# A change to a kernel

A Trainium2 kernel in Tile. Each change is traced through the code before it is run; then its result is given, and at the end why.

## The inputs

From the reference program:

~~~python
kernel_name = 'mk_adj_resnorm_d2_adj_512_70ba11'
def setup_inputs(seed: int = 0):
    np.random.seed(seed)
    _w = jnp.asarray
    def _rec_inputs():
        import jax
        import jax.numpy as jnp
        _gk = jax.random.key(seed)
        x = -0.0005207 + 1.001 * jax.random.normal(jax.random.fold_in(_gk, 1), (64, 256, 512), jnp.float32)
        _a = jax.random.bernoulli(jax.random.fold_in(_gk, 2), 0.0625, (64, 256, 256))
        _a = jnp.logical_or(_a, jnp.eye(256, dtype=bool))
        _af = _a.astype(jnp.float32)
        adj = _af
        _nm = jnp.ones((64, 256), dtype=bool)
        nodemask = _nm
        return x, adj, nodemask
    x, adj, nodemask = _rec_inputs()
    def _L0_gnn_setup():
        import jax, jax.numpy as jnp
        import numpy as np
        N = 4096
        F_IN = 512
        UNITS = 64
        HEADS = 8
        NEG_BIG = -10000000000.0
        key = jax.random.key(seed)
        ks = jax.random.split(key, 7)
        X = jax.random.normal(ks[0], (1, N, F_IN), dtype=jnp.float32)
        A = (jax.random.uniform(ks[1], (1, N, N)) < 0.008).astype(jnp.float32)
        A = jnp.maximum(A, jnp.eye(N, dtype=jnp.float32)[None])
        glorot = lambda k, shp: jax.random.uniform(k, shp, jnp.float32, -1.0, 1.0) * jnp.sqrt(6.0 / (shp[-2] + shp[-1]))
        W = glorot(ks[2], (HEADS, F_IN, UNITS))
        b = jnp.zeros((HEADS, UNITS), dtype=jnp.float32)
        a_self = glorot(ks[3], (HEADS, UNITS, 1))[..., 0]
        a_neigh = glorot(ks[4], (HEADS, UNITS, 1))[..., 0]
        return {'X': X, 'A': A, 'W': W, 'b': b, 'a_self': a_self, 'a_neigh': a_neigh}
    _L0_gnn_all = _L0_gnn_setup()
    _L0_gnn_in = {k: v for k, v in _L0_gnn_all.items() if k in ('W', 'b', 'a_self', 'a_neigh', )}
    del _L0_gnn_all
    def _L1_gnn_setup():
        import jax, jax.numpy as jnp
        import numpy as np
        HEADS = 8
        DIM_HEAD = 64
        LA = 0.33
        LD = 0.33
        LG = 0.33
        key = jax.random.key(seed)
        ks = jax.random.split(key, 6)
        B, N, D = (4, 1024, 512)
        inner = HEADS * DIM_HEAD
        x = jax.random.normal(ks[0], (B, N, D), jnp.float32)
        mask = jax.random.uniform(ks[1], (B, N)) < 0.9
        adjacency_mat = (jax.random.uniform(ks[2], (B, N, N)) < 0.05).astype(jnp.float32)
        distance_mat = jax.random.uniform(ks[3], (B, N, N), jnp.float32) * 5.0
        W_qkv = jax.random.normal(ks[4], (D, inner * 3), jnp.float32) * 0.02
        W_out = jax.random.normal(ks[5], (inner, D), jnp.float32) * 0.02
        b_out = jnp.zeros((D,), jnp.float32)
        return {'x': x, 'mask': mask, 'adjacency_mat': adjacency_mat, 'distance_mat': distance_mat, 'W_qkv': W_qkv, 'W_out': W_out, 'b_out': b_out}
    _L1_gnn_all = _L1_gnn_setup()
    _L1_gnn_in = {k: v for k, v in _L1_gnn_all.items() if k in ('W_qkv', 'W_out', 'b_out', )}
    del _L1_gnn_all
    return {
        "x": x,
        "adj": adj,
        "nodemask": nodemask,
        "L0_gnn_W": _L0_gnn_in["W"],
        "L0_gnn_b": _L0_gnn_in["b"],
        "L0_gnn_a_self": _L0_gnn_in["a_self"],
        "L0_gnn_a_neigh": _L0_gnn_in["a_neigh"],
        "L1_gnn_W_qkv": _L1_gnn_in["W_qkv"],
        "L1_gnn_W_out": _L1_gnn_in["W_out"],
        "L1_gnn_b_out": _L1_gnn_in["b_out"],
    }
~~~

## The kernel

This version passes the check below.

~~~python
from contextlib import ExitStack
import concourse.bass as bass
import concourse.tile as tile
from concourse import mybir
from concourse.masks import make_identity
from concourse._compat import with_exitstack
FT = mybir.dt.float32
U8 = mybir.dt.uint8
AF = mybir.ActivationFunctionType
ALU = mybir.AluOpType
AX = mybir.AxisListType
@with_exitstack
def kernel_body(
    ctx: ExitStack,
    tc: tile.TileContext,
    x: bass.AP,
    adj: bass.AP,
    nodemask: bass.AP,
    w0: bass.AP,
    b0: bass.AP,
    a_self: bass.AP,
    a_neigh: bass.AP,
    w_qkv: bass.AP,
    w_out: bass.AP,
    b_out: bass.AP,
    out: bass.AP,
):
    nc = tc.nc
    P = 128
    NB, N, F = x.shape
    H, _, U = w0.shape
    T = N // P
    C = F // P
    HG = H // 2
    UA = U + 1
    NEG = 1e10
    HIDE = 2.0**100
    TINY = 1e-30
    LA = 0.33
    L_BOTH = 0.33
    EPS = 1e-5
    consts = ctx.enter_context(tc.tile_pool(name="consts", bufs=1))
    io = ctx.enter_context(tc.tile_pool(name="io", bufs=3))
    work = ctx.enter_context(tc.tile_pool(name="work", bufs=2))
    small = ctx.enter_context(tc.tile_pool(name="small", bufs=4))
    dram = ctx.enter_context(
        tc.tile_pool(name="dram", bufs=3, space=bass.MemoryType.DRAM)
    )
    psum = ctx.enter_context(
        tc.tile_pool(name="psum", bufs=2, space=bass.MemoryType.PSUM)
    )
    def ps_tile(shape, name):
        return psum.tile(shape, FT, tag="mm", name=name, bufs=4)
    matmul = nc.tensor.matmul
    def transpose(dst, src):
        nc.tensor.transpose(dst, src, ident[: src.shape[0], : src.shape[0]])
    traced, last = set(), {}
    def in_order():
        new = []
        for ins in reversed(nc.cur_bb.bb.instructions):
            if ins.name in traced:
                break
            traced.add(ins.name)
            new.append(ins)
        for ins in reversed(new):
            if ins.engine in last:
                tc.add_manual_dep(
                    ins,
                    last[ins.engine],
                    mybir.DependencyInfo(
                        mybir.DependencyClass.NoSync, mybir.DependencyReason.DATA
                    ),
                    reason="order of the source",
                )
            last[ins.engine] = ins.name
    X, XB, ADJB, MROW = {}, {}, {}, {}
    B = 32
    Q = P // B
    def load_blocks(dst, src):
        for q in range(Q):
            nc.sync.dma_start(
                dst[q * B : (q + 1) * B],
                src.rearrange("(k r) (c q s) -> q r c k s", r=B, q=Q, s=B)[q],
            )
    def transpose_blocks(dst, src):
        nc.vector.transpose(
            dst.rearrange("p c n -> p (c n)"), src.rearrange("p c k s -> p (c k s)")
        )
    def load(b):
        if b > 0:
            XB[b] = io.tile([P, C, N // B, B], FT, tag="xb", name=f"xb_{b}", bufs=2)
            load_blocks(XB[b], x[b])
        ADJB[b] = io.tile([P, T, N // B, B], FT, tag="adj", name=f"adj_{b}", bufs=2)
        load_blocks(ADJB[b], adj[b])
        MROW[b] = io.tile([P, N], U8, tag="mask", name=f"mask_{b}", bufs=4)
        nc.sync.dma_start(MROW[b], nodemask[b].partition_broadcast(P))
    def load_rows(b):
        X[b] = io.tile([P, T, F], FT, tag="x", name=f"x_{b}", bufs=2)
        nc.sync.dma_start(X[b], x[b].rearrange("(t p) f -> p t f", p=P))
    load_rows(0)
    w0_sb = consts.tile([P, C, H, U], FT, name="w0_sb")
    a_bc = consts.tile([P, 2, F], FT, name="a_bc")
    mask_sb = io.tile([NB, N], U8, tag="mask", name="mask_sb", bufs=4)
    for c in range(C):
        nc.sync.dma_start(
            w0_sb[:, c], w0[:, c * P : (c + 1) * P, :].rearrange("h p u -> p h u")
        )
        if c == 0:
            nc.sync.dma_start(mask_sb, nodemask)
            for k, a in enumerate((a_self, a_neigh)):
                nc.sync.dma_start(
                    a_bc[:, k], a.rearrange("h u -> (h u)").partition_broadcast(P)
                )
    b0_bc = consts.tile([P, F], FT, name="b0_bc")
    nc.sync.dma_start(b0_bc, b0.rearrange("h u -> (h u)").partition_broadcast(P))
    load(0)
    if NB > 1:
        load(1)
    wqkv_sb = consts.tile([P, C, 3, H, U], FT, name="wqkv_sb")
    bo_bc = consts.tile([P, F], FT, name="bo_bc")
    wo_sb = consts.tile([P, C, F], FT, name="wo_sb")
    ident = consts.tile([P, P], FT, name="ident")
    make_identity(nc, ident)
    eps = consts.tile([P, 1], FT, name="eps")
    nc.vector.memset(eps, EPS)
    neg = consts.tile([P, 1], FT, name="neg")
    nc.vector.memset(neg, -NEG)
    ones = consts.tile([P, P // 4], FT, name="ones")
    nc.vector.memset(ones, 1.0 / LA)
    mhalf = consts.tile([P, T], FT, name="mhalf")
    nc.vector.memset(mhalf, -0.5)
    maskf = work.tile([NB, N], FT, tag="adjT", name="maskf", bufs=1)
    nc.vector.tensor_copy(maskf, mask_sb)
    pm = ps_tile([P, T, NB], "pm")
    for t in range(T):
        transpose(pm[:, t, :], maskf[:, t * P : (t + 1) * P])
    hide = consts.tile([P, T, NB], FT, name="hide")
    nc.vector.tensor_scalar(hide, pm, -1.0, HIDE, op0=ALU.add, op1=ALU.mult)
    m33 = consts.tile([P, T, NB], FT, name="m33")
    nc.vector.tensor_scalar_mul(m33, pm, L_BOTH)
    maskz = work.tile([NB, N], FT, tag="far", name="maskz", bufs=1)
    nc.vector.transpose(maskz, maskf)
    rowmask = consts.tile([P, NB // B, N // B, B], FT, name="rowmask")
    for g in range(NB // B):
        for k in range(Q):
            nc.sync.dma_start(
                rowmask[k * B : (k + 1) * B, g].rearrange("p i b -> p (i b)"),
                maskz[g * B : (g + 1) * B, :],
            )
    def load_weights1():
        for s in range(3):
            for c in range(C):
                nc.sync.dma_start(
                    wqkv_sb[:, c, s],
                    w_qkv[c * P : (c + 1) * P, :].rearrange(
                        "p (h s u) -> p s h u", s=3, u=U
                    )[:, s],
                )
        nc.sync.dma_start(bo_bc, b_out.partition_broadcast(P))
        nc.sync.dma_start(wo_sb, w_out.rearrange("(c p) f -> p c f", p=P))
        for c in range(C):
            nc.vector.tensor_scalar_mul(wqkv_sb[:, c, 0], wqkv_sb[:, c, 0], U**-0.5)
    def weighted(g, t, weights, v, b, what):
        av = ps_tile([P, HG, UA], f"av_{what}_{b}_{g}_{t}")
        for k in range(HG):
            h = g * HG + k
            for j in range(T):
                matmul(
                    av[:, k, :],
                    weights[h][:, j, t * P : (t + 1) * P],
                    v[:, j, h, :],
                    start=(j == 0),
                    stop=(j == T - 1),
                )
        return av
    def layernorm(dst, src, b, what):
        mv = small.tile([P, T, 2], FT, tag="mv", name=f"mv_{what}_{b}")
        for t in range(T):
            st = small.tile([P, 6], FT, tag="st", name=f"st_{what}_{b}_{t}")
            nc.vector.bn_stats(st, src[:, t, :])
            nc.vector.bn_aggr(mv[:, t, :], st)
        rstd = small.tile([P, T], FT, tag="rstd", name=f"rstd_{what}_{b}")
        nc.gpsimd.tensor_scalar_add(rstd, mv[:, :, 1], EPS)
        nc.gpsimd.tensor_tensor(rstd, rstd, mhalf, op=ALU.pow)
        def apply():
            shift = small.tile([P, T], FT, tag="shift", name=f"shift_{what}_{b}")
            nc.vector.scalar_tensor_tensor(
                shift, mv[:, :, 0], -1.0, rstd, op0=ALU.mult, op1=ALU.mult
            )
            for t in range(T):
                nc.scalar.activation(
                    dst[:, t, :],
                    src[:, t, :],
                    AF.Identity,
                    bias=shift[:, t : t + 1],
                    scale=rstd[:, t : t + 1],
                )
        return apply
    V0, GB, CCOL, AT, CT = {}, {}, {}, {}, {}
    def proj0(b):
        xT = work.tile([P, C, N], FT, tag="xT", name=f"xT_{b}")
        feat = work.tile([P, T, H, U], FT, tag="feat", name=f"feat_{b}", bufs=1)
        V0[b] = work.tile([P, T, H, UA], FT, tag="v0", name=f"v0_{b}", bufs=1)
        GB[b] = work.tile([P, H, N + 1], FT, tag="gb", name=f"gb_{b}", bufs=1)
        ecol = small.tile([P, T, 2, H], FT, tag="ecol", name=f"ecol_{b}", bufs=2)
        CCOL[b] = small.tile([P, T, H], FT, tag="ccol", name=f"ccol_{b}", bufs=2)
        wcol = small.tile([P, T, H], FT, tag="wcol", name=f"wcol_{b}", bufs=2)
        pa = work.tile([P, T, N], FT, tag="adjT", name=f"adjT_{b}", bufs=1)
        def adjacency():
            AT[b] = work.tile([P, T, N], FT, tag="at", name=f"at_{b}", bufs=1)
            CT[b] = work.tile([P, T, N], FT, tag="ct", name=f"ct_{b}", bufs=3)
            far = work.tile([P, T, N], FT, tag="far", name=f"far_{b}", bufs=1)
            nc.scalar.activation(far, pa, AF.Exp, scale=-1.0)
            nc.scalar.activation(AT[b], pa, AF.Exp, bias=neg, scale=NEG)
            nc.vector.tensor_add(CT[b], pa, far)
            mrow = small.tile([P, N], FT, tag="mf", name=f"mf_{b}", bufs=1)
            nc.gpsimd.tensor_copy(mrow, MROW[b])
            for j in range(T):
                nc.vector.scalar_tensor_tensor(
                    CT[b][:, j, :],
                    CT[b][:, j, :],
                    m33[:, j, b : b + 1],
                    mrow,
                    op0=ALU.mult,
                    op1=ALU.mult,
                )
            even = work.tile([P, N], FT, tag="far", name=f"even_{b}", bufs=1)
            nc.gpsimd.tensor_scalar(
                even, mrow, -LA / N, LA / N, op0=ALU.mult, op1=ALU.add
            )
            for j in range(T):
                nc.gpsimd.tensor_add(CT[b][:, j, :], CT[b][:, j, :], even)
        def from_rows():
            for t in range(T):
                pt = ps_tile([P, C, P], f"pt_{b}_{t}")
                for c in range(C):
                    transpose(pt[:, c, :], X[b][:, t, c * P : (c + 1) * P])
                nc.scalar.copy(xT[:, :, t * P : (t + 1) * P], pt)
        def rows():
            pr = ps_tile([H, 2, N], f"pr_{b}")
            for s in range(2):
                for t in range(T):
                    transpose(pr[:, s, t * P : (t + 1) * P], ecol[:, t, s, :])
            grow = small.tile([H, N + 1], FT, tag="grow", name=f"grow_{b}", bufs=1)
            nb = small.tile([H, 1], FT, tag="nb", name=f"nb_{b}", bufs=2)
            nc.vector.tensor_reduce(grow[:, N : N + 1], pr[:, 1, :], AX.X, ALU.max)
            nc.vector.tensor_scalar_mul(nb, grow[:, N : N + 1], -0.8)
            nc.scalar.activation(
                grow[:, :N], pr[:, 0, :], AF.Exp, bias=nb, scale=-0.8
            )
            nc.vector.tensor_scalar(
                grow[:, :N], grow[:, :N], 1.0, TINY, op0=ALU.min, op1=ALU.max
            )
            gs = dram.tile([H, N + 1], FT, tag="gs", name=f"gs_{b}")
            nc.sync.dma_start(gs, grow)
            nc.sync.dma_start(
                GB[b].rearrange("p h n -> p (h n)"),
                gs.rearrange("h n -> (h n)").partition_broadcast(P),
            )
        def columns():
            nd = small.tile([P, T, H], FT, tag="nd", name=f"nd_{b}", bufs=2)
            nc.vector.tensor_sub(
                nd,
                ecol[:, :, 1, :],
                GB[b][:, :, N].unsqueeze(1).to_broadcast([P, T, H]),
            )
            nc.scalar.activation(CCOL[b], nd, AF.Exp, scale=0.8)
            nc.scalar.activation(wcol, nd, AF.Exp, scale=0.2)
        def features(t):
            pf = ps_tile([P, F], f"pf_{b}_{t}")
            for c in range(C):
                matmul(
                    pf,
                    xT[:, c, t * P : (t + 1) * P],
                    w0_sb[:, c].rearrange("p h u -> p (h u)"),
                    start=(c == 0),
                    stop=(c == C - 1),
                )
            nc.vector.tensor_add(feat[:, t].rearrange("p h u -> p (h u)"), pf, b0_bc)
            prod = work.tile([P, 2, F], FT, tag="prod", name=f"prod_{b}_{t}", bufs=1)
            nc.vector.tensor_mul(prod, pf.unsqueeze(1).to_broadcast([P, 2, F]), a_bc)
            nc.vector.tensor_reduce(
                ecol[:, t],
                prod.rearrange("p s (h u) -> p s h u", u=U),
                AX.X,
                ALU.add,
            )
        def scaled(t):
            nc.gpsimd.tensor_mul(
                V0[b][:, t, :, :U],
                feat[:, t],
                wcol[:, t, :].unsqueeze(2).to_broadcast([P, H, U]),
            )
            nc.gpsimd.tensor_copy(V0[b][:, t, :, U], wcol[:, t, :])
        return dict(
            xT=lambda: transpose_blocks(xT, XB[b]),
            xT_rows=from_rows,
            aT=lambda: transpose_blocks(pa, ADJB[b]),
            rows=rows,
            columns=columns,
            adjacency=adjacency,
            features=features,
            scaled=scaled,
        )
    X1, NORM = {}, {}
    def attend0(b):
        o = work.tile([P, T, F], FT, tag="o", name=f"o0_{b}", bufs=1)
        pT = {}
        def weights(h):
            pT[h] = work.tile([P, T, N], FT, tag="pT", name=f"pT_{b}_{h}", bufs=8)
            for j in range(T):
                nc.vector.scalar_tensor_tensor(
                    pT[h][:, j, :],
                    GB[b][:, h, :N],
                    CCOL[b][:, j, h : h + 1],
                    AT[b][:, j, :],
                    op0=ALU.max,
                    op1=ALU.mult,
                )
        def values(g, t):
            av = weighted(g, t, pT, V0[b], b, "h0")
            rec = small.tile([P, HG], FT, tag="rec", name=f"rec0_{b}_{g}_{t}")
            nc.vector.reciprocal(rec, av[:, :, U])
            s = slice(g * HG * U, (g + 1) * HG * U)
            nc.vector.tensor_mul(
                o[:, t, s].rearrange("p (h u) -> p h u", u=U),
                av[:, :, :U],
                rec.unsqueeze(2).to_broadcast([P, HG, U]),
            )
        def end():
            X1[b] = io.tile([P, T, F], FT, tag="x1", name=f"x1_{b}", bufs=3)
            for t in range(T):
                nc.vector.scalar_tensor_tensor(
                    o[:, t, :], o[:, t, :], 0.0, X[b][:, t, :], op0=ALU.max, op1=ALU.add
                )
            NORM["l0", b] = layernorm(X1[b], o, b, "l0")
            X.pop(b)
        return dict(
            weights=weights, values=values, end=end, norm=lambda: NORM.pop(("l0", b))()
        )
    QK, V1 = {}, {}
    def proj1(b):
        hT = work.tile([P, C, N], FT, tag="xT", name=f"hT_{b}")
        QK[b] = work.tile([P, HG, 2, N], FT, tag="qk", name=f"qk_{b}", bufs=1)
        V1[b] = work.tile([P, T, H, U], FT, tag="v1", name=f"v1_{b}")
        hb = io.tile([P, C, N // B, B], FT, tag="hb", name=f"hb_{b}", bufs=1)
        hs = dram.tile([N, F], FT, tag="hs", name=f"hs_{b}")
        def rows_to_blocks():
            nc.sync.dma_start(hs.rearrange("(t p) f -> p t f", p=P), X1[b])
            load_blocks(hb, hs)
        def qk(g):
            pq = ps_tile([P, 2, N], f"pq_{b}_{g}")
            for s in range(2):
                for c in range(C):
                    matmul(
                        pq[:, s, :],
                        wqkv_sb[:, c, s, 2 * g : 2 * g + 2, :].rearrange(
                            "p h u -> p (h u)"
                        ),
                        hT[:, c, :],
                        start=(c == 0),
                        stop=(c == C - 1),
                    )
            nc.scalar.copy(QK[b][:, g], pq)
        def values(t):
            pv = ps_tile([P, F], f"pv_{b}_{t}")
            for c in range(C):
                matmul(
                    pv,
                    hT[:, c, t * P : (t + 1) * P],
                    wqkv_sb[:, c, 2].rearrange("p h u -> p (h u)"),
                    start=(c == 0),
                    stop=(c == C - 1),
                )
            nc.scalar.copy(V1[b][:, t].rearrange("p h u -> p (h u)"), pv)
        return dict(
            blocks=rows_to_blocks,
            hT=lambda: transpose_blocks(hT, hb),
            qk=qk,
            values=values,
        )
    PROBS, REC = {}, {}
    def softmax1(b):
        PROBS[b] = [
            work.tile([P, 2, T, N], FT, tag="p", name=f"p_{b}_{g}", bufs=4)
            for g in range(HG)
        ]
        both = {}
        def scores(g):
            pz = psum.tile([P, 2, T, N], FT, tag="sc", name=f"pz_{b}_{g}", bufs=2)
            for j in range(T):
                for r in range(2):
                    rows = slice(r * U, (r + 1) * U)
                    matmul(
                        pz[:, r, j, :],
                        QK[b][rows, g, 1, j * P : (j + 1) * P],
                        QK[b][rows, g, 0, :],
                        start=True,
                        stop=True,
                    )
            p = PROBS[b][g]
            for j in range(T):
                nc.scalar.activation(
                    p[:, :, j, :], pz[:, :, j, :], AF.Exp, bias=hide[:, j, b : b + 1]
                )
            both[g] = work.tile([P, 2, N], FT, tag="both", name=f"both_{b}_{g}", bufs=4)
            nc.vector.scalar_tensor_tensor(
                both[g], p[:, :, 0, :], TINY, p[:, :, 1, :], op0=ALU.add, op1=ALU.add
            )
        def sums(pd, g):
            for r in range(2):
                k = 2 * (g % 2) + r
                matmul(
                    pd[k * 32 : (k + 1) * 32, g // 2, :],
                    ones,
                    both[g][:, r, :],
                    start=True,
                    stop=True,
                    tile_position=(0, 32 * k),
                )
        PD = {}
        def row_sums():
            pd = ps_tile([P, 2, N], f"pd_{b}")
            for g in range(HG):
                sums(pd, g)
            PD[0] = pd
        def invert():
            K = 2 * N // B
            zd = work.tile([P, K, B], FT, tag="far", name=f"zd_{b}", bufs=1)
            nc.vector.transpose(
                zd.rearrange("p k s -> p (k s)"), PD[0].rearrange("p g n -> p (g n)")
            )
            inv = small.tile([P, K], FT, tag="inv", name=f"inv_{b}", bufs=2)
            nc.vector.reciprocal(inv, zd[:, :, 0])
            nc.vector.tensor_mul(
                inv.rearrange("p (g i) -> p g i", g=2),
                inv.rearrange("p (g i) -> p g i", g=2),
                rowmask[:, b // B, :, b % B].unsqueeze(1).to_broadcast([P, 2, N // B]),
            )
            nc.vector.tensor_copy(zd, inv.unsqueeze(2).to_broadcast([P, K, B]))
            rec = work.tile([P, 2, N], FT, tag="rec1", name=f"rec1_{b}", bufs=1)
            nc.vector.transpose(
                rec.rearrange("p g n -> p (g n)"), zd.rearrange("p k s -> p (k s)")
            )
            REC[b] = work.tile([P, 4, 2, N], FT, tag="rb", name=f"rb_{b}", bufs=1)
            rs = dram.tile([4, 2, N], FT, tag="rs", name=f"rs_{b}")
            nc.sync.dma_start(rs, rec[0:P:32])
            nc.sync.dma_start(
                REC[b].rearrange("p k g n -> p (k g n)"),
                rs.rearrange("k g n -> (k g n)").partition_broadcast(P),
            )
        return dict(scores=scores, sums=row_sums, invert=invert)
    def attend1(b):
        oT = work.tile([P, C, N], FT, tag="oT", name=f"oT_{b}", bufs=1)
        av = {}
        def weights(g):
            p, k = PROBS[b][g], 2 * (g % 2)
            nc.vector.tensor_mul(
                p,
                p,
                REC[b][:, k : k + 2, g // 2, :]
                .unsqueeze(2)
                .to_broadcast([P, 2, T, N]),
            )
            nc.vector.tensor_add(
                p, p, CT[b].unsqueeze(1).to_broadcast([P, 2, T, N])
            )
        def values(g):
            if g % 2 == 0:
                av[0] = ps_tile([P, 2, N], f"av1_{b}_{g}")
            for j in range(T):
                for r in range(2):
                    matmul(
                        av[0][r * U : (r + 1) * U, g % 2, :],
                        V1[b][:, j, 2 * g + r, :],
                        PROBS[b][g][:, r, j, :],
                        start=(j == 0),
                        stop=(j == T - 1),
                    )
            if g % 2 == 1:
                nc.scalar.copy(oT[:, g - 1 : g + 1, :], av[0])
        def residual():
            for t in range(T):
                nc.gpsimd.tensor_add(X1[b][:, t, :], X1[b][:, t, :], bo_bc)
        def project(t):
            po = ps_tile([P, F], f"po_{b}_{t}")
            for c in range(C):
                matmul(
                    po,
                    oT[:, c, t * P : (t + 1) * P],
                    wo_sb[:, c, :],
                    start=(c == 0),
                    stop=(c == C - 1),
                )
            nc.vector.tensor_add(X1[b][:, t, :], po, X1[b][:, t, :])
        def end():
            NORM["l1", b] = layernorm(X1[b], X1[b], b, "l1")
        def store():
            NORM.pop(("l1", b))()
            nc.sync.dma_start(out[b].rearrange("(t p) f -> p t f", p=P), X1[b])
        return dict(
            weights=weights, residual=residual, values=values, project=project, end=end, store=store
        )
    stages = dict(
        proj0=proj0, attend0=attend0, proj1=proj1, softmax1=softmax1, attend1=attend1
    )
    S = {}
    def do(stage, b, step, *args):
        if 0 <= b < NB:
            if (stage, b) not in S:
                S[stage, b] = stages[stage](b)
            S[stage, b][step](*args)
            in_order()
    def start():
        do("proj0", 0, "xT_rows")
        do("proj0", 0, "features", 0)
        do("proj0", 0, "features", 1)
        do("proj0", 0, "rows")
        do("proj0", 0, "aT")
        do("proj0", 0, "adjacency")
        do("proj0", 0, "columns")
        for t in range(T):
            do("proj0", 0, "scaled", t)
    def attention0_beside_projections1(b):
        do("proj1", b - 1, "qk", 0)
        if b + 2 < NB:
            load(b + 2)
        if b + 1 < NB:
            load_rows(b + 1)
        do("attend1", b - 3, "end")
        if b > 0:
            do("proj0", b, "columns")
            for t in range(T):
                do("proj0", b, "scaled", t)
        do("proj1", b - 1, "qk", 1)
        for h in range(H):
            do("attend0", b, "weights", h)
            if h == 0:
                do("attend1", b - 3, "store")
        do("proj1", b - 1, "qk", 2)
        do("attend1", b - 2, "weights", 0)
        do("attend0", b, "values", 0, 0)
        do("proj1", b - 1, "qk", 3)
        do("attend0", b, "values", 0, 1)
        do("attend1", b - 2, "weights", 1)
        do("proj1", b - 1, "values", 0)
        do("attend0", b, "values", 1, 0)
        do("proj0", b + 1, "xT")
        do("attend1", b - 2, "weights", 2)
        do("proj0", b + 1, "features", 0)
        do("attend1", b - 2, "weights", 3)
        do("attend0", b, "values", 1, 1)
        do("attend0", b, "end")
        do("proj0", b + 1, "aT")
        do("attend0", b, "norm")
        do("proj1", b, "blocks")
        do("attend1", b - 2, "residual")
        do("proj1", b - 1, "values", 1)
    def attention1_beside_projections0(b):
        for g in range(HG):
            do("attend1", b - 2, "values", g)
        do("proj0", b + 1, "adjacency")
        do("softmax1", b - 1, "scores", 0)
        do("softmax1", b - 1, "scores", 1)
        do("proj0", b + 1, "features", 1)
        do("softmax1", b - 1, "scores", 2)
        do("softmax1", b - 1, "scores", 3)
        do("attend1", b - 2, "project", 0)
        do("proj0", b + 1, "rows")
        do("proj1", b, "hT")
        do("attend1", b - 2, "project", 1)
        do("softmax1", b - 1, "sums")
        do("softmax1", b - 1, "invert")
    def end():
        b = NB - 1
        do("proj1", b, "qk", 0)
        do("attend1", b - 2, "end")
        do("attend1", b - 2, "store")
        do("proj1", b, "qk", 1)
        for g in range(HG):
            do("attend1", b - 1, "weights", g)
        do("proj1", b, "qk", 2)
        do("proj1", b, "qk", 3)
        for g in range(HG):
            do("attend1", b - 1, "values", g)
        do("softmax1", b, "scores", 0)
        do("softmax1", b, "scores", 1)
        do("proj1", b, "values", 0)
        do("softmax1", b, "scores", 2)
        do("softmax1", b, "scores", 3)
        do("attend1", b - 1, "residual")
        do("attend1", b, "residual")
        do("proj1", b, "values", 1)
        do("softmax1", b, "sums")
        do("softmax1", b, "invert")
        do("attend1", b - 1, "project", 0)
        do("attend1", b - 1, "project", 1)
        do("attend1", b - 1, "end")
        do("attend1", b - 1, "store")
        for g in range(HG):
            do("attend1", b, "weights", g)
            do("attend1", b, "values", g)
        do("attend1", b, "project", 0)
        do("attend1", b, "project", 1)
        do("attend1", b, "end")
        do("attend1", b, "store")
    in_order()
    start()
    load_weights1()
    in_order()
    for b in range(NB):
        attention0_beside_projections1(b)
        attention1_beside_projections0(b)
    end()
_INS = [
    "x",
    "adj",
    "nodemask",
    "L0_gnn_W",
    "L0_gnn_b",
    "L0_gnn_a_self",
    "L0_gnn_a_neigh",
    "L1_gnn_W_qkv",
    "L1_gnn_W_out",
    "L1_gnn_b_out",
]
def kernel(**inputs):
    import numpy as _np
    import concourse.bacc as _bacc
    import concourse.tile as _tile
    from concourse import mybir as _mybir
    from concourse.bass_utils import run_bass_kernel_spmd as _run
    nc = _bacc.Bacc("TRN2", target_bir_lowering=False, num_devices=1)
    arrays, args = {}, []
    for name in _INS:
        a = _np.ascontiguousarray(inputs[name])
        if a.dtype == _np.bool_:
            a = a.view(_np.uint8)
        arrays[f"in_{name}_dram"] = a
        args.append(
            nc.dram_tensor(
                f"in_{name}_dram",
                a.shape,
                _mybir.dt.from_np(a.dtype),
                kind="ExternalInput",
            ).ap()
        )
    args.append(
        nc.dram_tensor(
            "out_0_dram", inputs["x"].shape, _mybir.dt.float32, kind="ExternalOutput"
        ).ap()
    )
    with _tile.TileContext(nc) as tc:
        kernel_body(tc, *args)
    r = _run(nc, [arrays], core_ids=[0])
    return r.results[0]["out_0_dram"]
~~~

## The check

Each version is built for the chip and then run in the instruction-level simulator with its race detector on. The run must end, and the outputs must be finite and agree with the reference within bounds. A version can fail by a data race, a semaphore race, a deadlock, NaN or inf, wrong values, a read of memory that it has not written, or a refusal by the build. The simulator fills memory that was never written with NaN and refuses most reads of bytes that still belong to an earlier tile. Tile gives a tile its slot at its first write; tiles of one tag take their slots in the order in which the code first writes them, while other ready work may be reordered; a deadlock over slots is found when the kernel is built.

## Change 1, to the kernel above

~~~diff
--- before.py
+++ after.py
@@ -33,6 +33,7 @@
     C = F // P
     HG = H // 2
     UA = U + 1
+    UX = U + 2
     NEG = 1e10
     HIDE = 2.0**100
     TINY = 1e-30
@@ -98,24 +99,27 @@
         X[b] = io.tile([P, T, F], FT, tag="x", name=f"x_{b}", bufs=2)
         nc.sync.dma_start(X[b], x[b].rearrange("(t p) f -> p t f", p=P))
     load_rows(0)
-    w0_sb = consts.tile([P, C, H, U], FT, name="w0_sb")
-    a_bc = consts.tile([P, 2, F], FT, name="a_bc")
+    w0_sb = consts.tile([P, C, H, UX], FT, name="w0_sb")
+    a_bc = io.tile([P, 2, H, U], FT, tag="x1", name="a_bc", bufs=3)
     mask_sb = io.tile([NB, N], U8, tag="mask", name="mask_sb", bufs=4)
     for c in range(C):
         nc.sync.dma_start(
-            w0_sb[:, c], w0[:, c * P : (c + 1) * P, :].rearrange("h p u -> p h u")
+            w0_sb[:, c, :, :U],
+            w0[:, c * P : (c + 1) * P, :].rearrange("h p u -> p h u"),
         )
         if c == 0:
             nc.sync.dma_start(mask_sb, nodemask)
             for k, a in enumerate((a_self, a_neigh)):
                 nc.sync.dma_start(
-                    a_bc[:, k], a.rearrange("h u -> (h u)").partition_broadcast(P)
-                )
-    b0_bc = consts.tile([P, F], FT, name="b0_bc")
-    nc.sync.dma_start(b0_bc, b0.rearrange("h u -> (h u)").partition_broadcast(P))
+                    a_bc[:, k].rearrange("p h u -> p (h u)"),
+                    a.rearrange("h u -> (h u)").partition_broadcast(P),
+                )
+    b0_bc = consts.tile([P, H, UX], FT, name="b0_bc")
+    nc.vector.memset(b0_bc, 0.0)
+    nc.sync.dma_start(
+        b0_bc[:, :, :U], b0.rearrange("h u -> (h u)").partition_broadcast(P)
+    )
     load(0)
-    if NB > 1:
-        load(1)
     wqkv_sb = consts.tile([P, C, 3, H, U], FT, name="wqkv_sb")
     bo_bc = consts.tile([P, F], FT, name="bo_bc")
     wo_sb = consts.tile([P, C, F], FT, name="wo_sb")
@@ -129,6 +133,14 @@
     nc.vector.memset(ones, 1.0 / LA)
     mhalf = consts.tile([P, T], FT, name="mhalf")
     nc.vector.memset(mhalf, -0.5)
+    for c in range(C):
+        prod = work.tile([P, 2, H, U], FT, tag="p", name=f"wa_{c}", bufs=4)
+        nc.vector.tensor_mul(
+            prod, w0_sb[:, c, :, :U].unsqueeze(1).to_broadcast([P, 2, H, U]), a_bc
+        )
+        nc.vector.tensor_reduce(
+            w0_sb[:, c, :, U:].rearrange("p h s -> p s h"), prod, AX.X, ALU.add
+        )
     maskf = work.tile([NB, N], FT, tag="adjT", name="maskf", bufs=1)
     nc.vector.tensor_copy(maskf, mask_sb)
     pm = ps_tile([P, T, NB], "pm")
@@ -168,12 +180,12 @@
                 matmul(
                     av[:, k, :],
                     weights[h][:, j, t * P : (t + 1) * P],
-                    v[:, j, h, :],
+                    v[:, j, h, :UA],
                     start=(j == 0),
                     stop=(j == T - 1),
                 )
         return av
-    def layernorm(dst, src, b, what):
+    def layernorm(src, b, what):
         mv = small.tile([P, T, 2], FT, tag="mv", name=f"mv_{what}_{b}")
         for t in range(T):
             st = small.tile([P, 6], FT, tag="st", name=f"st_{what}_{b}_{t}")
@@ -189,7 +201,7 @@
             )
             for t in range(T):
                 nc.scalar.activation(
-                    dst[:, t, :],
+                    src[:, t, :],
                     src[:, t, :],
                     AF.Identity,
                     bias=shift[:, t : t + 1],
@@ -199,12 +211,9 @@
     V0, GB, CCOL, AT, CT = {}, {}, {}, {}, {}
     def proj0(b):
         xT = work.tile([P, C, N], FT, tag="xT", name=f"xT_{b}")
-        feat = work.tile([P, T, H, U], FT, tag="feat", name=f"feat_{b}", bufs=1)
-        V0[b] = work.tile([P, T, H, UA], FT, tag="v0", name=f"v0_{b}", bufs=1)
+        V0[b] = work.tile([P, T, H, UX], FT, tag="v0", name=f"v0_{b}", bufs=1)
         GB[b] = work.tile([P, H, N + 1], FT, tag="gb", name=f"gb_{b}", bufs=1)
-        ecol = small.tile([P, T, 2, H], FT, tag="ecol", name=f"ecol_{b}", bufs=2)
         CCOL[b] = small.tile([P, T, H], FT, tag="ccol", name=f"ccol_{b}", bufs=2)
-        wcol = small.tile([P, T, H], FT, tag="wcol", name=f"wcol_{b}", bufs=2)
         pa = work.tile([P, T, N], FT, tag="adjT", name=f"adjT_{b}", bufs=1)
         def adjacency():
             AT[b] = work.tile([P, T, N], FT, tag="at", name=f"at_{b}", bufs=1)
@@ -240,7 +249,7 @@
             pr = ps_tile([H, 2, N], f"pr_{b}")
             for s in range(2):
                 for t in range(T):
-                    transpose(pr[:, s, t * P : (t + 1) * P], ecol[:, t, s, :])
+                    transpose(pr[:, s, t * P : (t + 1) * P], V0[b][:, t, :, U + s])
             grow = small.tile([H, N + 1], FT, tag="grow", name=f"grow_{b}", bufs=1)
             nb = small.tile([H, 1], FT, tag="nb", name=f"nb_{b}", bufs=2)
             nc.vector.tensor_reduce(grow[:, N : N + 1], pr[:, 1, :], AX.X, ALU.max)
@@ -261,37 +270,30 @@
             nd = small.tile([P, T, H], FT, tag="nd", name=f"nd_{b}", bufs=2)
             nc.vector.tensor_sub(
                 nd,
-                ecol[:, :, 1, :],
+                V0[b][:, :, :, U + 1],
                 GB[b][:, :, N].unsqueeze(1).to_broadcast([P, T, H]),
             )
             nc.scalar.activation(CCOL[b], nd, AF.Exp, scale=0.8)
-            nc.scalar.activation(wcol, nd, AF.Exp, scale=0.2)
+            nc.scalar.activation(V0[b][:, :, :, U], nd, AF.Exp, scale=0.2)
         def features(t):
-            pf = ps_tile([P, F], f"pf_{b}_{t}")
-            for c in range(C):
-                matmul(
-                    pf,
-                    xT[:, c, t * P : (t + 1) * P],
-                    w0_sb[:, c].rearrange("p h u -> p (h u)"),
-                    start=(c == 0),
-                    stop=(c == C - 1),
-                )
-            nc.vector.tensor_add(feat[:, t].rearrange("p h u -> p (h u)"), pf, b0_bc)
-            prod = work.tile([P, 2, F], FT, tag="prod", name=f"prod_{b}_{t}", bufs=1)
-            nc.vector.tensor_mul(prod, pf.unsqueeze(1).to_broadcast([P, 2, F]), a_bc)
-            nc.vector.tensor_reduce(
-                ecol[:, t],
-                prod.rearrange("p s (h u) -> p s h u", u=U),
-                AX.X,
-                ALU.add,
-            )
+            for g in range(2):
+                s = slice(g * HG, (g + 1) * HG)
+                pf = ps_tile([P, HG, UX], f"pf_{b}_{t}_{g}")
+                for c in range(C):
+                    matmul(
+                        pf,
+                        xT[:, c, t * P : (t + 1) * P],
+                        w0_sb[:, c, s],
+                        start=(c == 0),
+                        stop=(c == C - 1),
+                    )
+                nc.vector.tensor_add(V0[b][:, t, s], pf, b0_bc[:, s])
         def scaled(t):
             nc.gpsimd.tensor_mul(
                 V0[b][:, t, :, :U],
-                feat[:, t],
-                wcol[:, t, :].unsqueeze(2).to_broadcast([P, H, U]),
-            )
-            nc.gpsimd.tensor_copy(V0[b][:, t, :, U], wcol[:, t, :])
+                V0[b][:, t, :, :U],
+                V0[b][:, t, :, U : U + 1].to_broadcast([P, H, U]),
+            )
         return dict(
             xT=lambda: transpose_blocks(xT, XB[b]),
             xT_rows=from_rows,
@@ -304,7 +306,6 @@
         )
     X1, NORM = {}, {}
     def attend0(b):
-        o = work.tile([P, T, F], FT, tag="o", name=f"o0_{b}", bufs=1)
         pT = {}
         def weights(h):
             pT[h] = work.tile([P, T, N], FT, tag="pT", name=f"pT_{b}_{h}", bufs=8)
@@ -318,22 +319,28 @@
                     op1=ALU.mult,
                 )
         def values(g, t):
+            if b not in X1:
+                X1[b] = io.tile([P, T, F], FT, tag="x1", name=f"x1_{b}", bufs=3)
             av = weighted(g, t, pT, V0[b], b, "h0")
             rec = small.tile([P, HG], FT, tag="rec", name=f"rec0_{b}_{g}_{t}")
             nc.vector.reciprocal(rec, av[:, :, U])
             s = slice(g * HG * U, (g + 1) * HG * U)
             nc.vector.tensor_mul(
-                o[:, t, s].rearrange("p (h u) -> p h u", u=U),
+                X1[b][:, t, s].rearrange("p (h u) -> p h u", u=U),
                 av[:, :, :U],
                 rec.unsqueeze(2).to_broadcast([P, HG, U]),
             )
         def end():
-            X1[b] = io.tile([P, T, F], FT, tag="x1", name=f"x1_{b}", bufs=3)
             for t in range(T):
                 nc.vector.scalar_tensor_tensor(
-                    o[:, t, :], o[:, t, :], 0.0, X[b][:, t, :], op0=ALU.max, op1=ALU.add
-                )
-            NORM["l0", b] = layernorm(X1[b], o, b, "l0")
+                    X1[b][:, t, :],
+                    X1[b][:, t, :],
+                    0.0,
+                    X[b][:, t, :],
+                    op0=ALU.max,
+                    op1=ALU.add,
+                )
+            NORM["l0", b] = layernorm(X1[b], b, "l0")
             X.pop(b)
         return dict(
             weights=weights, values=values, end=end, norm=lambda: NORM.pop(("l0", b))()
@@ -479,6 +486,31 @@
                     )
             if g % 2 == 1:
                 nc.scalar.copy(oT[:, g - 1 : g + 1, :], av[0])
+        PO = {}
+        def values_project(g):
+            pav = ps_tile([P, N], f"av1_{b}_{g}")
+            for j in range(T):
+                for r in range(2):
+                    matmul(
+                        pav[r * U : (r + 1) * U, :],
+                        V1[b][:, j, 2 * g + r, :],
+                        PROBS[b][g][:, r, j, :],
+                        start=(j == 0),
+                        stop=(j == T - 1),
+                    )
+            nc.scalar.copy(oT[:, g, :], pav)
+            if g == 0:
+                PO[0] = psum.tile([P, T, F], FT, tag="sc", name=f"po_{b}", bufs=2)
+            for t in range(T):
+                matmul(
+                    PO[0][:, t, :],
+                    oT[:, g, t * P : (t + 1) * P],
+                    wo_sb[:, g, :],
+                    start=(g == 0),
+                    stop=(g == C - 1),
+                )
+                if g == C - 1:
+                    nc.vector.tensor_add(X1[b][:, t, :], PO[0][:, t, :], X1[b][:, t, :])
         def residual():
             for t in range(T):
                 nc.gpsimd.tensor_add(X1[b][:, t, :], X1[b][:, t, :], bo_bc)
@@ -494,12 +526,18 @@
                 )
             nc.vector.tensor_add(X1[b][:, t, :], po, X1[b][:, t, :])
         def end():
-            NORM["l1", b] = layernorm(X1[b], X1[b], b, "l1")
+            NORM["l1", b] = layernorm(X1[b], b, "l1")
         def store():
             NORM.pop(("l1", b))()
             nc.sync.dma_start(out[b].rearrange("(t p) f -> p t f", p=P), X1[b])
         return dict(
-            weights=weights, residual=residual, values=values, project=project, end=end, store=store
+            weights=weights,
+            residual=residual,
+            values=values,
+            values_project=values_project,
+            project=project,
+            end=end,
+            store=store,
         )
     stages = dict(
         proj0=proj0, attend0=attend0, proj1=proj1, softmax1=softmax1, attend1=attend1
@@ -513,8 +551,8 @@
             in_order()
     def start():
         do("proj0", 0, "xT_rows")
-        do("proj0", 0, "features", 0)
-        do("proj0", 0, "features", 1)
+        for t in range(T):
+            do("proj0", 0, "features", t)
         do("proj0", 0, "rows")
         do("proj0", 0, "aT")
         do("proj0", 0, "adjacency")
@@ -540,20 +578,20 @@
         do("proj1", b - 1, "qk", 2)
         do("attend1", b - 2, "weights", 0)
         do("attend0", b, "values", 0, 0)
+        do("proj0", b + 1, "xT")
         do("proj1", b - 1, "qk", 3)
+        do("attend1", b - 2, "weights", 1)
         do("attend0", b, "values", 0, 1)
-        do("attend1", b - 2, "weights", 1)
         do("proj1", b - 1, "values", 0)
+        do("attend1", b - 2, "weights", 2)
+        do("attend1", b - 2, "weights", 3)
         do("attend0", b, "values", 1, 0)
-        do("proj0", b + 1, "xT")
-        do("attend1", b - 2, "weights", 2)
-        do("proj0", b + 1, "features", 0)
-        do("attend1", b - 2, "weights", 3)
         do("attend0", b, "values", 1, 1)
         do("attend0", b, "end")
-        do("proj0", b + 1, "aT")
+        do("proj0", b + 1, "features", 0)
         do("attend0", b, "norm")
         do("proj1", b, "blocks")
+        do("proj0", b + 1, "aT")
         do("attend1", b - 2, "residual")
         do("proj1", b - 1, "values", 1)
     def attention1_beside_projections0(b):
@@ -567,10 +605,10 @@
         do("softmax1", b - 1, "scores", 3)
         do("attend1", b - 2, "project", 0)
         do("proj0", b + 1, "rows")
+        do("softmax1", b - 1, "sums")
+        do("softmax1", b - 1, "invert")
         do("proj1", b, "hT")
         do("attend1", b - 2, "project", 1)
-        do("softmax1", b - 1, "sums")
-        do("softmax1", b - 1, "invert")
     def end():
         b = NB - 1
         do("proj1", b, "qk", 0)
@@ -581,31 +619,31 @@
             do("attend1", b - 1, "weights", g)
         do("proj1", b, "qk", 2)
         do("proj1", b, "qk", 3)
-        for g in range(HG):
-            do("attend1", b - 1, "values", g)
         do("softmax1", b, "scores", 0)
         do("softmax1", b, "scores", 1)
         do("proj1", b, "values", 0)
         do("softmax1", b, "scores", 2)
         do("softmax1", b, "scores", 3)
+        for g in range(HG):
+            do("attend1", b - 1, "values", g)
+        do("softmax1", b, "sums")
+        do("softmax1", b, "invert")
         do("attend1", b - 1, "residual")
         do("attend1", b, "residual")
         do("proj1", b, "values", 1)
-        do("softmax1", b, "sums")
-        do("softmax1", b, "invert")
         do("attend1", b - 1, "project", 0)
         do("attend1", b - 1, "project", 1)
         do("attend1", b - 1, "end")
         do("attend1", b - 1, "store")
         for g in range(HG):
             do("attend1", b, "weights", g)
-            do("attend1", b, "values", g)
-        do("attend1", b, "project", 0)
-        do("attend1", b, "project", 1)
+            do("attend1", b, "values_project", g)
         do("attend1", b, "end")
         do("attend1", b, "store")
     in_order()
     start()
+    if NB > 1:
+        load(1)
     load_weights1()
     in_order()
     for b in range(NB):
~~~

### Trace

1. The diff, in order.
- `UX = U + 2` = 66. `w0_sb` becomes [P,4,8,66], `a_bc` moves to io tag "x1" (3 slots), `b0_bc` becomes [P,8,66] with a memset and then a DMA.
- `load(1)` moves to after `start()`.
- New `wa_{c}` tiles in tag "p" (4 slots) fill `w0_sb[:, c, :, U:]`.
- `weighted` reads `:UA`; `layernorm` works in place.
- `V0` is [P,2,8,66]; `feat`, `ecol`, `wcol` and `o` are gone; `rows`, `columns`, `features`, `scaled` use V0.
- `X1[b]` is first written in `attend0.values`.
- New `values_project` with `PO` in PSUM tag "sc".
- Main loop: `xT`, `weights`, `features 0`, `aT`, `sums`, `invert` move.
- `end()`: the four `scores` of b now precede the `values` of b-1; `sums`/`invert` move up; the last batch uses `values_project`.

2. Weight columns. `prod` is [P,2,8,64] = 1024 floats, the size of a "p" tile ([P,2,2,256]). The reduce over X gives [P,2,8]; the target `w0_sb[:, c, :, U:].rearrange("p h s -> p s h")` is also [P,2,8]. Index s=0 comes from `a_self`, s=1 from `a_neigh`, as `ecol` had it. All 66 columns are written before `features` reads them: 0..63 by DMA, 64..65 by the reduce.

3. `b0_bc`. The memset zeroes everything, so columns 64..65 add 0, and the old scores also came from `pf` without bias. The DMA destination `b0_bc[:, :, :U]` is [128,8,64] while the source is [128,512]. Is unequal rank with equal element count accepted? The other DMAs printed have equal shapes, and `a_bc` got a rearrange for it. The Trainium skill does not say. This stays an open risk of refusal at build.

4. `features`. `pf` is [128,4,66] = 1056 bytes, inside one 2 KiB bank; the Trainium skill's PSUM page caps a matmul output at one bank. Group g=0 covers heads 0..3, g=1 heads 4..7, each in its own tile. The add reads one PSUM and one SBUF operand, legal on VectorE.

5. V0 life, with one slot. Batch 0: `features` writes V0_0, `rows` transposes columns 64 and 65, `columns` reads 65 and overwrites 64 with exp(0.2 nd), `scaled` multiplies columns 0..63. Column 64 is read by `rows` before it is overwritten. In the trip for b, V0_{b+1} is first written by `features(b+1,0)`, which stands after `values(1,1)` of b, the last reader of V0_b. The order in code agrees with the one slot, for b=0, b=30 and b=62 alike; at b=63 the `do` is skipped.

6. X1, with three slots. `a_bc` takes one and ends after the four `wa` products. At b=3, X1_3 is first written in `values(0,0)`; X1_0's last reader is the DMA of `store(0)`, issued after `weights 0` of b=3, which is earlier. No cycle. In-place `scalar_tensor_tensor` and `activation` read and write the same elements, so they meet no offset overlap.

7. Tag "xT", two slots. First writes go xT_b, hT_{b-1}, xT_{b+1}, hT_b. xT_{b+1} needs xT_b, last read by `features(b,1)` in the previous trip. hT_b needs hT_{b-1}, last read by `values(b-1,1)` at the end of the same attention0 part. Both are earlier in the code.

8. `invert` moved ahead of `hT`. REC_{b-1} takes the one "rb" slot from REC_{b-2}, read by `weights(b-2)` in the attention0 part, earlier. "far" goes far, even, zd in code order. Closed.

9. `values_project`. `pav` is [128,256], one bank; r=0 writes partitions 0..63, r=1 64..127, so the interleaved groups sit in different quadrants, which the PSUM page gives as independent. `PO` is 4 KiB, two banks, one per t, with `start` only at g=0; the group stays open over g without a second clear in its bank. "mm" 4 banks plus "sc" 2×2 banks = 8. The `residual` of b precedes the final add.

10. Tag "p" in `end()`, b=63. Is a slot free when `scores(63,0)` writes `p_63_0`? The tag has `bufs=4`, and each batch owns four tiles, `for g in range(HG)`. In the trip for 63, `softmax1` of 62 filled p_62_0..3: all four slots. `weights(62,g)` in `end()` rewrites these in place, so they stay live. Their last readers are the PE matmuls `PROBS[b][g][:, r, j, :]` in `values(62,g)`.

11. In the main loop, `attend1 values(b-2)` for all g comes first and `scores(b-1)` after, so four slots suffice. In `end()` the new order is `scores 0`, `scores 1`, `proj1 values 0`, `scores 2`, `scores 3`, and only then `attend1 values(62,g)`.

12. Can the scheduler escape by pulling `values(62,0)` ahead? `in_order()` runs after each `do` and adds for each instruction a dependency on `last[ins.engine]`, so PE keeps source order. The chain by hand:
- PE issues `scores(63,0)` into pz_63_0 and `scores(63,1)` into pz_63_1; both "sc" slots are taken.
- ACT's Exp of `scores(63,0)` must write `p_63_0`, and needs p_62_0's slot.
- That slot is released after PE's `values(62,0)`.
- PE's next steps are `proj1 values(63,0)` and `scores(63,2)`. The latter needs a "sc" slot, freed only when ACT has read pz_63_0, which is the blocked Exp.
- `values(62,0)` stands behind `scores(63,2)` on PE.

So Exp waits for `values(62,0)`, that for `scores(63,2)`, that for Exp. Even the ACT side alone would hold: `proj1 values(63,0)` copies through ACT behind the blocked Exps.

13. Does some other release break the cycle? The `wa_{c}` tiles ended in the setup; no fifth slot exists; the diff leaves `bufs=4` on `PROBS`. Tags "both" (4 slots, read by `sums(62)` in the trip for 63) and "qk" do not enter it.

14. Weighing. The slot cycle over "p", "sc" and PE order in `end()` holds on every schedule, and is expected to be found as the kernel is built. The unequal DMA shapes for `b0_bc` are only a possible refusal. The remaining moves close. The forecast is a deadlock.

Verdict before the run: it deadlocks (chance of passing: 3 in 100).

### Result

The version deadlocked.

~~~text
DeadlockException: Deadlock detected!
Tile p_63_0_22377 (needed by I-22386, InstActivation from kernel.py::410) is waiting for a slot of tag 'p' of pool 'work' (bufs=4); all of that tag's slots are held by p_62_0_22239, p_62_1_22240, p_62_2_22241, p_62_3_22242.
Tile pz_63_2_22405 (needed by I-22406, InstMatmult from kernel.py::401) is waiting for a slot of tag 'sc' of pool 'psum' (bufs=2); all of that tag's slots are held by pz_63_0_22381, pz_63_1_22390.
If the tiles on a line above must be live at the same time, raise bufs= for their tag or give some of them another tag.
  line 691, in kernel: with _tile.TileContext(nc) as tc:
~~~

## Trying a fix

Steps 10 to 12 found this fault. The message's p_63_0 waits for a slot of tag 'p' held by p_62_0 to p_62_3, and pz_63_2 waits for pz_63_0 and pz_63_1. The repair must put `attend1` `values` of 62 ahead of the first scores of 63.

~~~diff
--- before.py
+++ after.py
@@ -620,4 +620,6 @@
         do("proj1", b, "qk", 2)
         do("proj1", b, "qk", 3)
+        for g in range(HG):
+            do("attend1", b - 1, "values", g)
         do("softmax1", b, "scores", 0)
         do("softmax1", b, "scores", 1)
@@ -625,6 +627,4 @@
         do("softmax1", b, "scores", 2)
         do("softmax1", b, "scores", 3)
-        for g in range(HG):
-            do("attend1", b - 1, "values", g)
         do("softmax1", b, "sums")
         do("softmax1", b, "invert")
~~~

With `values` of 62 first, its matmuls wait only for `weights` of 62, so all four slots of tag 'p' come free and each Exp of batch 63 can run and release its "sc" slot. `PO` later needs one "sc" slot, after all scores are read; `oT` of 63 follows both `project` steps of 62. The build reached scheduling, so the unequal DMA shapes of step 3 were accepted at the call. What remains is a later refusal of them, or a value or space fault hidden by the deadlock, which looks unlikely. Chance of passing: 90 in 100.

The patched version passed the check.

The run confirms the cure of the slot cycle on the simulator; the patched version was not run on a chip. It gives up the change's scores-before-values order in `end()`. "must put `attend1` `values` of 62 ahead of the first scores of 63" is too strong: by the code, ahead of `scores(63,2)` would do. "wait only for `weights` of 62" omits `V1[b]` and a "mm" slot.

## Why change 1 failed

The rule comes from code and message together: a slot wait must be met by work that the order pinned by `in_order()` lets come earlier. Tag "p" has `bufs=4`, and one batch owns all four slots. Before the change, `end()` called the `values` of b-1 ahead of the scores of b, so the last readers of those four tiles were issued before the next batch asked for a slot. After it, `values(62,0)` stands behind `scores(63,2)` on TensorE, which needs an "sc" slot that only the Exps blocked on tag "p" can free.

On a chip. The build stops while the instructions are being ordered, so no program exists and nothing reaches a chip.

The trace in hindsight. Right, by the right cause: step 12 decided it, resting on steps 10 and 11.

One remark in step 12 is false: "Even the ACT side alone would hold". Were "sc" not full, TensorE would pass `scores(63,2)` and `scores(63,3)` and reach `values(62,0)`, which needs only a free "mm" slot beyond inputs already made; the waiting `pv` copy holds one of four. That would free `p_62_0`. This variant was not run.

Step 3's doubt, the [128,8,64] DMA from a [128,512] source, is settled: the patched version keeps those lines and passes, so the build accepts them.

To carry over. When a change moves a batch's producers ahead of the previous batch's last readers, and per-engine order is pinned, count the slots of every tag between them: four "p" tiles per batch with `bufs=4` leave none to spare. A full tag alone is not a deadlock; ask whether its last readers stand, in their engine's order, behind work that waits for the blocked writer.
